# A change to a kernel

A Trainium2 kernel in raw Bass. Each change is traced through the code before it is run; then its result is given, and at the end why.

## The inputs

From the reference program:

~~~python
kernel_name = 'mk_adj_ffn_d1_adj_r2_4bbfc5'
~~~

The reference program's inputs, by name, type and shape:

~~~text
x: float32 [10000, 128]
adj: float32 [10000, 10000]
L0_gnn_item_feat: float32 [10000, 128]
L0_gnn_W_item: float32 [128, 128]
L0_gnn_b_item: float32 [128]
L0_gnn_W_user: float32 [128, 128]
L0_gnn_b_user: float32 [128]
L0_ffn_gate_w: float32 [128, 8]
L0_ffn_gate_b: float32 [8]
L0_ffn_w1: float32 [8, 128, 512]
L0_ffn_b1: float32 [8, 512]
L0_ffn_w2: float32 [8, 512, 128]
L0_ffn_b2: float32 [8, 128]
~~~

## The kernel

This version passes the check below. Parts that the changes do not touch are left out, as marked.

~~~python
from contextlib import ExitStack
import concourse.bass as bass
from concourse import mybir
ALU = mybir.AluOpType
ACT = mybir.ActivationFunctionType
AX = mybir.AxisListType
F32 = mybir.dt.float32
F32R = mybir.dt.float32r
U32 = mybir.dt.uint32
HID = 128
USERS = 10000
ITEMS = 10000
TILES = 4
TP = 125
BLOCK = TILES * TP
BLOCKS = USERS // BLOCK
FULL = ITEMS // 128
REM = ITEMS - FULL * 128
PACK = 3 * REM
CHUNKS = FULL + 1
SIZES = [4] * 19 + [3]
GROUPS = len(SIZES)
FIRST = [sum(SIZES[:g]) for g in range(GROUPS)]
# ... lines 24 to 26 left out
PER_RAW = GROUPS // RAW
PEEL = 4
COUNTED = BLOCKS - 3
EARLY = 2
assert sum(SIZES) == CHUNKS and GMAX <= 4 and BLOCKS * BLOCK == USERS
EXPERTS = 8
FF = 512
FC = FF // 128
CAP = -(-5 * USERS // (4 * EXPERTS))
WHOLE = ((4, 124), (3, 124), (3, 124), (3, 114))
RANK_UNITS = (WHOLE,) * 6 + (((4, 124), (3, 124), (3, 124), (2, 125)), ((4, 122), (4, 122), (3, 102)))
UNIT_SHAPE = [shape for units in RANK_UNITS for shape in units]
UNITS = len(UNIT_SHAPE)
RANK_AT = [sum(len(units) for units in RANK_UNITS[:r]) for r in range(EXPERTS + 1)]
RANK = [r for r, units in enumerate(RANK_UNITS) for _ in units]
UNIT_AT = [sum(t * p for t, p in units[:k]) for units in RANK_UNITS for k in range(len(units))]
UNIT_END = [at + t * p for at, (t, p) in zip(UNIT_AT, UNIT_SHAPE)]
UNIT = max(t * p for t, p in UNIT_SHAPE)
UNITS_E = len(WHOLE)
# ... lines 46 to 58 stand in the diff
HM_RING = 2
REC = 132
C_GATE, C_RSTD, C_NB, C_TOK = 128, 129, 130, 131
NO_TOKEN = 16384
assert COUNTED * BLOCK > EXPERTS * UNIT_END[EARLY - 1]
BEYOND = 1.0e6
ALL_OF_17 = (BLOCKS // 2 - 1) * TILES * 16
ALL_LANDED = BLOCKS // 2 * TILES * 16
EPS = 1e-5
CLIP = 1.0e4
W2 = FC * HID + FC + 1
COLS = {}
# ... lines 71 to 83 stand in the diff
            return ctx.enter_context(nc.sbuf_tensor(name, shape, dt))
        def sem(name):
            return ctx.enter_context(nc.semaphore(name))
        cst_at = -(-nc.sbuf_base // 32) * 32
        cst = sb("cst", [128, NCONST])
        w_user_lo = nc.alloc_sbuf_tensor_at("w_user_lo", [128, HID], F32R, offset=cst_at + 4 * COLS["w_user"][0])
        tri = nc.alloc_sbuf_tensor_at("tri", [TP, TP], F32R, offset=cst_at + 4 * COLS["tri"][0])
        w_user_hi = sb("w_user_hi", [128, HID], F32R)
        def const(name, rows=128):
            a, b = COLS[name]
            return cst[0:rows, a:b]
        ident = const("ident")
        turn_w = cst[:, COLS["ident"][0]:COLS["gate_w"][1]]
        h_hi = sb("h_hi", [128, CHUNKS * HID], F32R)
        h_at = nc.sbuf_base
        h_lo = sb("h_lo", [128, CHUNKS * HID], F32R)
        h_raw = nc.alloc_sbuf_tensor_at("h_raw", [128, CHUNKS * HID], F32, offset=h_at)
        raw_at = nc.sbuf_base
# ... lines 102 to 108 stand in the diff
        rows = sb("rows", [TP, TILES, HID])
        xlT_lo = nc.alloc_sbuf_tensor_at("xlT_lo", [128, BLOCK], F32R, offset=rows_at)
        cols_at = -(-nc.sbuf_base // 32) * 32
        colsT = sb("colsT", [128, BLOCK])
        xlT_hi = nc.alloc_sbuf_tensor_at("xlT_hi", [128, BLOCK], F32R, offset=cols_at)
        gnn = sb("gnn", [128, BLOCK])
        w_item, b_item = gnn[:, 0:HID], gnn[:, HID:2 * HID]
        late = sb("late", [128, 2 * TILES * REC])
# ... lines 117 to 142 left out
        place = sb("place", [TP, TILES, EXPERTS])
        placed = sb("placed", [TP, TILES, EXPERTS])
        pos1 = sb("pos1", [TP, TILES])
        drop = sb("drop", [TP, TILES])
        slotf = sb("slotf", [TP, TILES])
        slot = sb("slot", [TP, 2, TILES], U32)
        tok = sb("tok", [TP, 2, TILES])
# ... lines 150 to 162 stand in the diff
        def tail(rows, ring, *shape):
            n = 1
            for s in shape:
                n *= s
            a = tail_at[0]
            tail_at[0] += ring * n
            assert tail_at[0] <= RAW * GMAX * BLOCK
# ... lines 170 to 175 left out
        weight_slots = -(-tail_at[0] // (GMAX * BLOCK))
        recq = tail(TP, BODY, 4, REC)
        x2q = tail(TP, 2, 4, HID)
        early_slots = -(-tail_at[0] // (GMAX * BLOCK))
# ... lines 180 to 182 left out
        SORT_AT = 16 * HID
        w1_hi, w1_lo = in_h_lo(SORT_AT, FF), in_h_lo(SORT_AT + 2 * FF, FF)
        x2q_hi, x2q_lo = in_h_lo(SORT_AT + 4 * FF, UNIT), in_h_lo(SORT_AT + 4 * FF + 2 * UNIT, UNIT)
        FFN_HIGH = (SORT_AT + 4 * FF + 4 * UNIT - 1) // (GMAX * HID) + 1
        assert FFN_HIGH <= GROUPS - HI_RING
        yT = tail(128, YT_RING, UNIT)
        y, ypos, yneg, ymask = (tail(TP, 1, 4 * HID) for _ in range(4))
# ... lines 190 to 197 stand in the diff
        _, ps_x, _, ps_h0, ps_h1 = bank[2:7]
        TURN = HID + EXPERTS
        ps_turn, ps_turn_last = ([t[0:TP, a:a + 2 * TURN].rearrange("p (j c) -> p j c", j=2) for t, a in pair]
                                 for pair in (((bank[2], 0), (bank[4], 0)),
                                              ((bank[6], 0), (bank[7], 2 * EXPERTS))))
        ps_count = bank[7][0:TP, 0:EXPERTS]
        ps_total = bank[7][0:TP, EXPERTS:2 * EXPERTS]
        ps_h = [ps_h0, ps_h1]
# ... lines 206 to 217 stand in the diff
        items_loaded = [sem(f"items_loaded{i}") for i in range(2)]
        h_product = sem("h_product")
        h_biased = sem("h_biased")
        h_hi_ready = sem("h_hi_ready")
        h_lo_ready = sem("h_lo_ready")
        h_packed = sem("h_packed")
        raw_loaded = [sem(f"raw_loaded{i}") for i in range(RAW)]
        hi_ready = sem("hi_ready")
        lo_ready = sem("lo_ready")
        hi_used = sem("hi_used")
# ... lines 228 to 246 left out
        x1_ready = sem("x1_ready")
        var_ready = sem("var_ready")
        rstd_ready = sem("rstd_ready")
        norm_ready = sem("norm_ready")
        shifted = sem("shifted")
        exp_done = sem("exp_done")
        run_ready = sem("run_ready")
# ... lines 254 to 260 stand in the diff
        w2_loaded = [sem(f"w2_loaded{i}") for i in range(2)]
        recq_loaded = [sem(f"recq_loaded{i}") for i in range(BODY)]
        x2q_ready = sem("x2q_ready")
        x2q_turned = sem("x2q_turned")
        x2q_hi_ready = sem("x2q_hi_ready")
        x2q_lo_ready = sem("x2q_lo_ready")
        w1_hi_ready = sem("w1_hi_ready")
# ... lines 268 to 281 left out
        class Chain:
            def __init__(self, eng, s, per):
                self.eng, self.s, self.per, self.n, self.base = eng, s, per, 0, 0
            def round(self, r):
                assert self.n in (0, self.per), (self.n, self.per)
                self.n, self.base = 0, r * self.per
            def did(self, ins):
                ins.then_inc(self.s, 1)
                self.n += 1
            def link(self, ins):
                self.did(ins)
                self.eng.wait_ge(self.s, self.base + self.n)
        def blocks(eng, body):
            for i in range(PEEL // 2):
                for q in range(2):
                    body(i, q)
            with eng.Fori(PEEL // 2, BLOCKS // 2 - 1) as i:
# ... lines 299 to 307 left out
        def is_last(b, of=1):
            return isinstance(b, int) and b >= BLOCKS - of
# ... lines 310 to 317 left out
        def group_cols(g):
            return SIZES[g] * BLOCK
        def full_cols(g):
            return (SIZES[g] - (g == GROUPS - 1)) * BLOCK
        def loads(b, g):
            extra = 1 if g % RAW == (GROUPS - 1) % RAW else 0
            return (b * (PER_RAW + extra) + g // RAW + 1 + (1 if g == GROUPS - 1 else 0)) * 16
# ... lines 325 to 327 left out
        def wait_on_pool(pool, s, n, cell=0):
            pool.wait_ge(s, n)
            return nc.gpsimd.tensor_tensor(carrier_pool[:, cell:cell + 1], one[:, 0:1], one[:, 0:1], ALU.add)
        block = ctx.enter_context(nc.Block())
        @block.sync
        def _(sp):
            def load_items(g):
# ... lines 335 to 338 left out
                sp.dma_start(items[:, g % 2, 0:b - a], items_t[:, a:b]).then_inc(items_loaded[g % 2], 16)
            def body(i, q):
                b = i * 2 + q
                fixed = isinstance(b, int)
                for g in range(GROUPS):
                    if not fixed or b > 0 or g >= RAW:
                        sp.wait_ge(lo_used, b * GROUPS + g - RAW + 1)
                    last = g == GROUPS - 1
                    n = (SIZES[g] - last) * BLOCK
                    a = FIRST[g] * BLOCK
                    adj_b = adj_m[b] if fixed else adj_m[bass.ds(b, 1), :, :].rearrange("o p n -> (o p) n")
                    sp.dma_start(raw[:, g % RAW, 0:n], adj_b[:, a:a + n],
                                 max_dma_last_dim=16384).then_inc(raw_loaded[g % RAW], 16)
                    if fixed and b == 1 and g == 2:
                        pack_h()
                    if last:
                        rem_b = adj_r[b] if fixed else adj_r[bass.ds(b, 1), :, :].rearrange("o p n -> (o p) n")
                        sp.dma_start(raw[0:PACK, g % RAW, n:n + BLOCK], rem_b).then_inc(raw_loaded[g % RAW], 16)
                    if fixed and b == 0 and g + 2 < GROUPS:
                        load_items(g + 2)
            def pack_h():
                sp.wait_ge(set_up, 8)
                sp.wait_ge(h_lo_ready, GROUPS)
# ... lines 362 to 364 left out
            sp.dma_start(cst[:, :], consts).then_inc(consts_loaded, 16)
            sp.dma_start(gnn[:, 0:2 * HID], item_consts).then_inc(consts_loaded, 16)
# ... lines 367 to 374 left out
            def load_w1(r):
                w1_e = w1[bass.ds(expert[r], 1), :, :].rearrange("o p n -> (o p) n")
# ... lines 377 to 379 left out
            def load_w2(r):
                w2_e = w2[bass.ds(expert[r], 1), :, :].rearrange("o p n -> (o p) n")
# ... lines 382 to 384 left out
            def load_rec(n):
                at, t = expert[RANK[n]] * SLOTS_E + UNIT_AT[n], tiles(n)
# ... lines 387 to 397 left out
                sp.dma_start(recq[0:slot_rows(n), n % BODY, 0:t, :].rearrange("p j c -> p (j c)"),
                             rec_d[bass.ds(at, unit_cols(n)), :].rearrange("(p j) c -> p (j c)", j=t)
                             ).then_inc(recq_loaded[n % BODY], 16)
            def store_last_x1():
                sp.wait_ge(x1_ready, BLOCKS)
                sp.dma_start(out[(BLOCKS - 1) * BLOCK:USERS, :].rearrange("(p j) d -> p j d", j=TILES),
                             rec[:, 1, :, 0:HID]).then_inc(stored, 16)
            sp.wait_ge(lo_used, (BLOCKS - 1) * GROUPS + RAW + weight_slots)
            load_w1(0)
            load_w2(0)
            sp.wait_ge(lo_used, (BLOCKS - 1) * GROUPS + RAW + early_slots)
            for n in range(UNITS):
                r, k = RANK[n], n - RANK_AT[RANK[n]]
                if n == UNITS_E:
                    store_last_x1()
                    sp.wait_ge(order_ready, 2)
                    expert.append(sp.value_load(order_rest[0:1, 1:2], min_val=0, max_val=EXPERTS - 1))
# ... lines 415 to 419 left out
                if n == UNITS_E:
                    load_w2(1)
                    expert.extend(sp.value_load(order_rest[0:1, m:m + 1], min_val=0, max_val=EXPERTS - 1)
# ... lines 423 to 434 left out
        def _(act):
            x_rows = x.rearrange("(r j) d -> r (j d)", j=TILES)
            parts = ((0, 112), (112, TP))
            def load_x(i, q):
                b = i * 2 + q
                for lo, hi in parts:
                    act.dma_start(xb[lo:hi, :, :].rearrange("p j d -> p (j d)"),
# ... lines 442 to 447 stand in the diff
                m = n - HID if g == GROUPS - 1 else n
                last = nc.scalar.copy(h_hi[:, a:a + m], h_raw[:, a:a + m])
                if m < n:
                    last = nc.scalar.copy(h_hi[0:REM, a + m:a + n], h_raw[0:REM, a + m:a + n])
                last.then_inc(h_hi_ready, 1)
            def high(b, g):
                act.wait_ge(raw_loaded[g % RAW], loads(b, g))
                if not isinstance(b, int) or b > 0 or g >= HI_RING:
                    act.wait_ge(hi_used, b * GROUPS + g - HI_RING + 1)
                    act.wait_ge(lo_ready, b * GROUPS + g - HI_RING + 1)
                if g == HI_RING - 1 and (not isinstance(b, int) or b > 0):
                    act.wait_ge(lo_used, b * GROUPS)
# ... lines 460 to 464 left out
            def take_gnn(n, q):
                act.wait_ge(lo_used, (n + 1) * GROUPS)
                if not isinstance(n, int) or n > 0:
                    act.wait_ge(x1_turned, n)
                nc.scalar.activation(gnn[:, 0:BLOCK], acc[q][:, 0:BLOCK], ACT.Relu,
                                     bias=const("b_user")).then_inc(gnn_ready, 1)
            def take_x1(n, q, pairs):
# ... lines 472 to 475 left out
                for half, turned in enumerate(ps_turn_last if is_last(n) else ps_turn):
# ... lines 477 to 486 left out
            def take_xl(b):
# ... lines 488 to 490 left out
                nc.scalar.copy(xlT_hi[:, :], ps_x[:, 0:BLOCK]).then_inc(xlT_ready, 1)
            def exps(m):
                act.wait_ge(shifted, m + 1)
                nc.scalar.activation(ex[:, :, :], lgm[:, :, :], ACT.Exp).then_inc(exp_done, 1)
            def body(i, q):
                b = i * 2 + q
# ... lines 497 to 502 stand in the diff
                        take_gnn(b - 1, 1 - q)
                    if g == 6:
                        normalize_x(b)
                    if g == 7 and (not fixed or b > 1):
                        exps(b - 2)
                    if g == 8 and not is_last(b):
                        act.wait_ge(xl_ready, b + 1)
                        load_x(i + q, 1 - q)
                    if g == 6 and is_last(b):
                        take_x1(b - 1, 0, i + q - 1)
                    if g == 10 and (not fixed or 0 < b < BLOCKS - 1):
                        take_x1(b - 1, 1 - q, i + q - 1)
                    if g == 11 and is_last(b):
# ... lines 516 to 518 left out
                    if g == 13:
                        if not fixed or b > 0:
# ... lines 521 to 524 left out
            nc.scalar.copy(w_user_hi[:, :], const("w_user")).then_inc(w_user_hi_ready, 1)
# ... lines 526 to 597 left out
                    take_mid(at - LAG_MID)
                if has(at, LAG_Y, 3):
                    take_y(at - LAG_Y)
            steps(act, step)
        @block.vector
        def _(dve):
            v = nc.vector
# ... lines 605 to 611 stand in the diff
            gate_b = const("gate_b", TP).rearrange("p (j e) -> p j e", j=TILES)
            def each(t):
                return t[:, :].unsqueeze(2).broadcast_to([TP, TILES, EXPERTS])
            def h_bias(g):
                dve.wait_ge(h_product, g + 1)
                n, a = SIZES[g], FIRST[g] * HID
                m = n - 1 if g == GROUPS - 1 else n
                last = v.tensor_tensor(h_raw[:, a:a + m * HID].rearrange("p (c d) -> p c d", d=HID),
                                       ps_h[g % 2][:, 0:m * HID].rearrange("p (c d) -> p c d", d=HID),
                                       b_item.unsqueeze(1).broadcast_to([128, m, HID]), ALU.add)
                if m < n:
                    last = v.tensor_tensor(h_raw[0:REM, a + m * HID:a + n * HID], ps_h[g % 2][0:REM, m * HID:n * HID],
                                           b_item[0:REM, :], ALU.add)
                last.then_inc(h_biased, 1)
            def h_low(g):
                dve.wait_ge(h_hi_ready, g + 1)
                a, n = FIRST[g] * HID, SIZES[g] * HID
                m = n - HID if g == GROUPS - 1 else n
                last = v.tensor_tensor(h_lo[:, a:a + m], h_raw[:, a:a + m], h_hi[:, a:a + m].bitcast(F32), ALU.subtract)
                if m < n:
                    last = v.tensor_tensor(h_lo[0:REM, a + m:a + n], h_raw[0:REM, a + m:a + n],
                                           h_hi[0:REM, a + m:a + n].bitcast(F32), ALU.subtract)
                last.then_inc(h_lo_ready, 1)
            def low(b, g):
                dve.wait_ge(hi_ready, b * GROUPS + g + 1)
# ... lines 637 to 643 left out
            def variance(rows_of, stats, means, out_var, own_chain, done):
                for j in range(TILES):
                    last = v.bn_stats(stats[:, j, :], rows_of[:, j, 0:HID])
                own_chain.did(last)
# ... lines 648 to 650 left out
                own_chain.link(last)
                v.tensor_scalar(out_var[:, :].unsqueeze(2), means[:, :, 1:2], EPS, None,
                                ALU.add).then_inc(done, 1)
            def x_variance(i, q):
                b = i * 2 + q
                x_chain.round(b)
                dve.wait_ge(x_loaded[q], (i + 1) * 32)
                variance(xb[:, :, :], xst, xmv, xve, x_chain, x_var)
            def x_offset(b):
# ... lines 660 to 662 left out
                v.scalar_tensor_tensor(out=xnb[:, :].unsqueeze(2), in0=xmv[:, :, 0:1], scalar=-1.0,
                                       in1=xrs[:, :].unsqueeze(2), op0=ALU.mult,
                                       op1=ALU.mult).then_inc(x_norm, 1)
            def xl_low(b):
                dve.wait_ge(xlT_ready, b + 1)
                v.tensor_tensor(xlT_lo[:, :], ps_x[:, 0:BLOCK], xlT_hi[:, :].bitcast(F32),
                                ALU.subtract).then_inc(xlT_lo_ready, 1)
            def add_x(n):
                dve.wait_ge(gnn_ready, n + 1)
                dve.wait_ge(xT_loaded, (n + 1) * 16)
                v.tensor_tensor(gnn[:, :], gnn[:, :], xT[:, :], ALU.add).then_inc(x1T_ready, 1)
            def x1_variance(n, q):
                x1_chain.round(n)
                dve.wait_ge(x1_ready, n + 1)
                variance(rec[:, q, :, :], st, mv, ve, x1_chain, var_ready)
            def x1_offset(n, q):
                dve.wait_ge(rstd_ready, n + 1)
                v.scalar_tensor_tensor(out=rec[:, q, :, C_NB:C_NB + 1], in0=mv[:, :, 0:1], scalar=-1.0,
                                       in1=rec[:, q, :, C_RSTD:C_RSTD + 1], op0=ALU.mult,
                                       op1=ALU.mult).then_inc(norm_ready, 1)
            def choose(n, q):
                chain.round(n)
                dve.wait_ge(x1_ready, n + 1)
                dve.wait_ge(rstd_ready, n + 1)
                for half, turned in enumerate(ps_turn_last if is_last(n) else ps_turn):
                    pair = slice(2 * half, 2 * half + 2)
                    chain.link(v.tensor_tensor(lg[:, pair, :], turned[:, :, HID:TURN],
                                               rec[:, q, pair, C_RSTD:C_RSTD + 1].broadcast_to([TP, 2, EXPERTS]),
                                               ALU.mult))
                chain.link(v.tensor_tensor(lg[:, :, :], lg[:, :, :], gate_b, ALU.add))
                chain.did(v.tensor_scalar(tok[:, :, :], tok[:, :, :], float(BLOCK), None, ALU.add))
                chain.link(v.tensor_reduce(mx[:, :], lg[:, :, :], AX.X, ALU.max))
                v.tensor_tensor(lgm[:, :, :], lg[:, :, :], each(mx), ALU.subtract).then_inc(shifted, 1)
            def pick(n):
                dve.wait_ge(shifted, n + 1)
                chain.link(v.scalar_tensor_tensor(out=wmask[:, :, :], in0=lgm[:, :, :], scalar=0.0, in1=rev,
                                                  op0=ALU.is_ge, op1=ALU.mult))
                chain.link(v.tensor_reduce(best[:, :], wmask[:, :, :], AX.X, ALU.max))
                chain.link(v.tensor_tensor(oh[:, :, :], rev, each(best), ALU.is_equal))
                chain.did(v.tensor_copy(run[:, 0, :], oh[:, 0, :]))
# ... lines 703 to 729 stand in the diff
            def by_place(t):
                return t.unsqueeze(2).broadcast_to([1, EXPERTS, EXPERTS])
            def scratch_at(at):
                def scratch(n):
                    at[0] += n
                    return h_raw[0:1, at[0] - n:at[0]]
                return scratch
            def note_landed(link, kept, late_unit, n):
                link(v.tensor_scalar(late_unit, const("unit_end", 1), kept, None, ALU.is_gt))
                v.tensor_scalar(landed_at[:, n:n + UNITS_E], late_unit, float(TILES * 16),
                                float(ALL_OF_17), ALU.mult, ALU.add).then_inc(order_ready, 1)
            def find_first():
                first_chain.round(0)
# ... lines 743 to 746 left out
                dve.wait_ge(hi_used, (BLOCKS - 1) * GROUPS + 5)
                first_chain.link(v.scalar_tensor_tensor(out=key, in0=cut[0:1, :], scalar=float(2 * EXPERTS),
                                                        in1=number, op0=ALU.mult, op1=ALU.add))
                first_chain.link(v.tensor_tensor(more, by_place(key), by_expert(key), ALU.is_ge))
                first_chain.link(v.tensor_reduce(rank, more, AX.X, ALU.add))
                first_chain.link(v.tensor_scalar(leads, rank, float(EXPERTS), None, ALU.is_equal))
                first_chain.did(v.tensor_scalar(lead[:, :], leads, BEYOND, None, ALU.mult))
                first_chain.did(v.tensor_tensor(of_e, leads, number, ALU.mult))
                first_chain.link(v.tensor_tensor(of_n, leads, cut[0:1, :], ALU.mult))
                first_chain.did(v.tensor_reduce(placed_e, of_e, AX.X, ALU.add))
                first_chain.link(v.tensor_reduce(kept, of_n, AX.X, ALU.add))
                first_chain.did(v.tensor_scalar(order[:, 0:1], placed_e, -1.0, float(EXPERTS), ALU.mult, ALU.add))
                note_landed(first_chain.link, kept, scratch(UNITS_E), 0)
            def find_rest():
                rest_chain.round(0)
                scratch = scratch_at([0])
                kept_e, key, rank, placed_e, of_n = (scratch(EXPERTS) for _ in range(5))
                kept = scratch(1)
# ... lines 765 to 772 stand in the diff
                rest_chain.link(v.tensor_tensor(key, key, lead[:, :], ALU.add))
                rest_chain.link(v.tensor_tensor(more, by_place(key), by_expert(key), ALU.is_ge))
                rest_chain.link(v.tensor_reduce(rank, more, AX.X, ALU.add))
                rest_chain.link(v.tensor_tensor(here, by_expert(rank), by_place(number), ALU.is_equal))
                rest_chain.did(v.tensor_tensor(of_e, here, by_expert(number), ALU.mult))
                rest_chain.link(v.tensor_tensor(of_n, here[:, 1, :], cut[0:1, :], ALU.mult))
                rest_chain.did(v.tensor_reduce(placed_e, of_e, AX.X, ALU.add))
                rest_chain.link(v.tensor_reduce(kept, of_n, AX.X, ALU.add))
                rest_chain.did(v.tensor_scalar(order_rest, placed_e, -1.0, float(EXPERTS), ALU.mult, ALU.add))
                note_landed(rest_chain.link, kept, scratch(UNITS_E), UNITS_E)
            def assign(n, q):
                dve.wait_ge(count_done, n + 1)
                dve.wait_ge(run_ready, n + 1)
                chain.link(v.tensor_tensor(place[:, :, :], run[:, :, :].bitcast(F32),
                                           ps_count.unsqueeze(1).broadcast_to([TP, TILES, EXPERTS]), ALU.add))
                chain.link(v.tensor_tensor(placed[:, :, :], place[:, :, :], oh[:, :, :], ALU.mult))
                chain.link(v.tensor_reduce(pos1[:, :], placed[:, :, :], AX.X, ALU.add))
            def settle(n, q):
                chain.did(v.tensor_scalar(over[:, :], pos1[:, :], float(CAP), None, ALU.is_gt))
                chain.did(v.tensor_scalar(base[:, :], best[:, :], -float(SLOTS_E), float(SLOTS - 1),
                                          ALU.mult, ALU.add))
                chain.did(v.tensor_tensor(counts[:, :], counts[:, :].bitcast(F32), run[:, 3, :].bitcast(F32), ALU.add))
                dve.wait_ge(exp_done, n + 1)
                chain.did(v.tensor_reduce(exs[:, :], ex[:, :, :], AX.X, ALU.add))
                chain.link(v.tensor_scalar(rec[:, q, :, C_TOK:C_TOK + 1].bitcast(U32), tok[:, 0, :].unsqueeze(2),
                                           0.0, None, ALU.add))
                chain.did(v.scalar_tensor_tensor(out=drop[:, :], in0=pos1[:, :], scalar=0.5, in1=over[:, :],
                                                 op0=ALU.is_lt, op1=ALU.max))
                chain.did(v.tensor_tensor(slotf[:, :], base[:, :], pos1[:, :], ALU.add))
                chain.link(v.reciprocal(rec[:, q, :, C_GATE:C_GATE + 1], exs[:, :].unsqueeze(2)))
                chain.did(v.scalar_tensor_tensor(out=kept_out[:, q, :], in0=drop[:, :], scalar=-BEYOND,
                                                 in1=tok[:, 1, :], op0=ALU.mult, op1=ALU.add))
                v.scalar_tensor_tensor(out=slot[:, q, :], in0=drop[:, :], scalar=BEYOND,
                                       in1=slotf[:, :], op0=ALU.mult, op1=ALU.add).then_inc(slots_ready, 1)
            def body(i, q):
                b = i * 2 + q
                fixed = isinstance(b, int)
                for g in range(GROUPS):
                    low(b, g)
                    if fixed and b == 0 and g + 1 < GROUPS:
                        h_low(g + 1)
                    if fixed and b == 0 and g + 2 < GROUPS:
                        h_bias(g + 2)
                    if g == 1:
                        x_offset(b)
                    if g == 2 and (not fixed or b > 1):
                        choose(b - 2, q)
                    if g == 3 and (not fixed or b > 1):
                        pick(b - 2)
                    if is_last(b):
                        if g == 4:
# ... lines 824 to 830 stand in the diff
                        if g == 10:
                            pick(b - 1)
                        if g == 11:
                            find_first()
                        if g == 12:
                            assign(b - 1, 0)
                            settle(b - 1, 0)
                    if g == 7 and (not fixed or b > 1):
                        assign(b - 2, q)
                    if g == 8 and (not fixed or b > 1):
                        settle(b - 2, q)
                    if g == 5 and (not fixed or 0 < b < BLOCKS - 1):
                        add_x(b - 1)
# ... lines 844 to 850 stand in the diff
                        xl_low(b)
                    if g == 17 and (not fixed or b < BLOCKS - 1):
                        x_variance(i + q, 1 - q)
                    if g == 19 and fixed and b == 0:
                        dve.wait_ge(h_product, GROUPS)
                        v.memset(rec[:, :, :, :], 0.0)
            v.memset(one[:, :], 1.0).then_inc(set_up, 1)
            v.memset(neghalf[:, :], -0.5).then_inc(set_up, 1)
            dve.wait_ge(consts_loaded, 32)
            v.tensor_copy(tok[:, :, :].rearrange("p a j -> p (a j)"), const("tok", TP)).then_inc(set_up, 1)
            v.tensor_scalar(counts[:, :], const("gate_b", TP)[:, 0:EXPERTS], 0.0, None, ALU.mult).then_inc(set_up, 1)
            v.tensor_copy(tri[:, :], const("tri", TP)).then_inc(set_up, 1)
# ... lines 863 to 865 left out
            v.tensor_tensor(w_user_lo[:, :], const("w_user"), w_user_hi[:, :].bitcast(F32),
                            ALU.subtract).then_inc(w_user_lo_ready, 1)
            for lo, hi in ((32, 64), (64, 128)):
                v.tensor_scalar(h_hi[lo:hi, FULL * HID:CHUNKS * HID], ident[lo:hi, :], 0.0, None,
                                ALU.mult).then_inc(set_up, 1)
            v.memset(colsT[:, 0:HID], 1.0 / HID).then_inc(gate_mean_set, 1)
            dve.wait_ge(gate_mean_done, 1)
            v.tensor_tensor(const("gate_w"), const("gate_w"), ps_x[:, 0:EXPERTS], ALU.subtract).then_inc(gate_centred, 1)
# ... lines 874 to 888 left out
            def gate_and_add(n):
# ... lines 890 to 894 left out
                mask = mask.bitcast(U32)
                if n > 0:
                    dve.wait_ge(yout_ready, n)
                v.tensor_tensor(yf.rearrange("p (j d) -> p j d", j=t),
                                ps_out[0:p, 0:d].rearrange("p (j d) -> p j d", j=t),
                                recq[0:p, r, 0:t, C_GATE:C_GATE + 1].broadcast_to([p, t, HID]),
                                ALU.mult).then_inc(y_gated, 1)
# ... lines 902 to 904 left out
                v.tensor_scalar(mask, yf, 0.0, 0.0, ALU.mult, ALU.not_equal).then_inc(y_parts, 1)
                dve.wait_ge(y_parts, n * 3 + 1)
                v.tensor_tensor(pos, pos, neg, ALU.add).then_inc(y_parts, 1)
# ... lines 908 to 912 left out
                v.tensor_scalar(tokq[0:p, u, 0:t].unsqueeze(2).bitcast(U32), recq[0:p, r, 0:t, C_TOK:C_TOK + 1].bitcast(U32),
                                0, None, ALU.add)
                v.tensor_tensor(yout[0:p, u, 0:t, :], yf.rearrange("p (j d) -> p j d", j=t), recq[0:p, r, 0:t, 0:HID],
                                ALU.add).then_inc(yout_ready, 1)
# ... lines 917 to 942 left out
        def _(pool):
# ... lines 944 to 953 left out
            def scatter(m, q):
                wait_on_pool(pool, slots_ready, m + 1, q)
                for j in range(TILES):
                    p.indirect_dma_start(rec_d, bass.IndirectOffsetOnAxis(ap=slot[:, q, j:j + 1], axis=0),
                                         rec[:, q, j, :], None, bounds_check=SLOTS - 1,
                                         oob_is_err=False).then_inc(scattered[q], 16)
            def pass_on(q):
                for j in range(TILES):
# ... lines 962 to 1011 stand in the diff
                pool.wait_ge(yout_ready, n + 1)
                for j in range(tiles(n)):
                    p.indirect_dma_start(out, bass.IndirectOffsetOnAxis(
                        ap=tokq[0:slot_rows(n), n % YRING, j:j + 1].bitcast(U32), axis=0),
                        yout[0:slot_rows(n), n % YRING, j, :], None, bounds_check=USERS - 1,
                        oob_is_err=False).then_inc(sent[n % YRING], 16)
        @block.tensor
        def _(pe):
# ... lines 1020 to 1029 left out
            def high_part(b, q, g):
                fixed = isinstance(b, int)
                if fixed and b == 0:
                    pe.wait_ge(h_hi_ready, g + 1)
                    pe.wait_ge(h_lo_ready, g + 1)
                elif g == 0 and (not fixed or b > 1):
                    pe.wait_ge(gnn_ready, b - 1)
                pe.wait_ge(hi_ready, b * GROUPS + g + 1)
                for c in range(min(SIZES[g], FULL - FIRST[g])):
                    k = FIRST[g] + c
                    a = a_hi[:, g % HI_RING, c * BLOCK:(c + 1) * BLOCK]
                    nc.tensor.matmul(acc[q][:, 0:BLOCK], h_hi[:, k * HID:(k + 1) * HID], a,
                                     start=(k == 0), stop=False)
                    last = nc.tensor.matmul(acc[q][:, 0:BLOCK], h_lo[:, k * HID:(k + 1) * HID], a,
                                            start=False, stop=False)
                last.then_inc(hi_used, 1)
            def low_part(b, q, g):
                pe.wait_ge(lo_ready, b * GROUPS + g + 1)
                for c in range(min(SIZES[g], FULL - FIRST[g])):
                    k = FIRST[g] + c
                    last = nc.tensor.matmul(acc[q][:, 0:BLOCK], h_hi[:, k * HID:(k + 1) * HID],
                                            a_lo[:, g % RAW, c * BLOCK:(c + 1) * BLOCK],
                                            start=False, stop=False)
                if g == GROUPS - 1:
# ... lines 1054 to 1056 left out
                    last = nc.tensor.matmul(acc[q][:, 0:BLOCK], h_hi[:, FULL * HID:CHUNKS * HID],
                                            a_hi[:, g % HI_RING, c * BLOCK:(c + 1) * BLOCK],
# ... lines 1059 to 1067 left out
            def users(b, q):
                pe.wait_ge(xlT_lo_ready, b + 1)
                nc.tensor.matmul(acc[q][:, 0:BLOCK], w_user_hi[:, :], xlT_hi[:, :], start=False, stop=False)
                nc.tensor.matmul(acc[q][:, 0:BLOCK], w_user_lo[:, :], xlT_hi[:, :], start=False, stop=False)
                nc.tensor.matmul(acc[q][:, 0:BLOCK], w_user_hi[:, :], xlT_lo[:, :], start=False,
                                 stop=False).then_inc(users_done, 1)
            def turn_x1(n):
# ... lines 1075 to 1078 left out
                turned = ps_turn_last if is_last(n) else ps_turn
# ... lines 1080 to 1087 left out
            def total(m):
                pe.wait_ge(run_ready, m + 1)
                nc.tensor.matmul(ps_total, ones, run[:, 3, :], start=True, stop=False)
                nc.tensor.matmul(ps_total, ones, counts[:, :], start=False, stop=True).then_inc(total_done, 1)
            def body(i, q):
                b = i * 2 + q
                fixed = isinstance(b, int)
                for g in range(GROUPS):
                    if fixed and b == 0 and g + 2 < GROUPS:
# ... lines 1097 to 1100 left out
                    elif not fixed or b > 0:
                        low_part(b - 1, 1 - q, GROUPS - 1)
                    if g == 4 and (not fixed or b > 1):
                        if fixed and b == BLOCKS - 2:
                            total(b - 2)
                        count(b - 2)
                    if g == (3 if is_last(b) else 5) and (not fixed or b > 0):
# ... lines 1108 to 1112 left out
                    if is_last(b):
                        if g == 10:
                            count(b - 1)
                        if g >= GROUPS - EARLY:
                            turn_slots(g - GROUPS + EARLY)
# ... lines 1118 to 1161 left out
            nc.tensor.matmul(ps_x[:, 0:EXPERTS], colsT[:, 0:HID], const("gate_w"), start=True,
# ... lines 1163 to 1167 left out
            low_part(BLOCKS - 1, 1, GROUPS - 1)
# ... lines 1169 to 1198 left out
def kernel(x, adj, L0_gnn_item_feat, L0_gnn_W_item, L0_gnn_b_item, L0_gnn_W_user, L0_gnn_b_user,
           L0_ffn_gate_w, L0_ffn_gate_b, L0_ffn_w1, L0_ffn_b1, L0_ffn_w2, L0_ffn_b2):
    import numpy as np
    import concourse.bacc as bacc
    from concourse.bass_utils import run_bass_kernel_spmd
    adj_t = np.asarray(adj).reshape(BLOCKS, TP, TILES, ITEMS).transpose(0, 3, 2, 1)
    adj_m = np.ascontiguousarray(
        adj_t[:, :FULL * 128].reshape(BLOCKS, FULL, 128, TILES, TP).transpose(0, 2, 1, 3, 4)
    ).reshape(BLOCKS, 128, FULL * BLOCK)
    adj_r = np.tile(adj_t[:, FULL * 128:].reshape(BLOCKS, REM, BLOCK), (1, 3, 1))
    consts = np.zeros((128, NCONST), np.float32)
    def put(name, a):
        lo, hi = COLS[name]
        consts[:a.shape[0], lo:hi] = a
    q = np.arange(TP)
    put("ident", np.eye(128, dtype=np.float32))
    put("tri", (q[:, None] < q[None, :]).astype(np.float32))
    put("rev", np.tile((EXPERTS - np.arange(EXPERTS)).astype(np.float32), (TP, TILES)))
    tok = q[:, None] * TILES + np.arange(TILES)[None, :] - BLOCK
    put("tok", np.concatenate([tok, tok + BEYOND], axis=1).astype(np.float32))
    put("w_user", np.asarray(L0_gnn_W_user).T)
# ... lines 1220 to 1234 stand in the diff
        "items_t": np.ascontiguousarray(np.asarray(L0_gnn_item_feat).T),
        "x": np.ascontiguousarray(np.asarray(x)),
        "x_t": np.ascontiguousarray(np.asarray(x).reshape(BLOCKS, TP, TILES, HID).transpose(0, 3, 2, 1)
                                    ).reshape(BLOCKS, HID, BLOCK),
        "consts": consts,
        "item_consts": np.concatenate([np.asarray(L0_gnn_W_item).T, np.tile(np.asarray(L0_gnn_b_item), (128, 1))],
                                      axis=1),
        "w1": np.ascontiguousarray(np.asarray(L0_ffn_w1)),
        "w2": np.concatenate([
# ... lines 1244 to 1249 stand in the diff
           for name, a in arrays.items()]
    rec_d = nc.dram_tensor("records", (SLOTS, REC), F32, kind="Internal").ap()
    out = nc.dram_tensor("out", (USERS, HID), F32, kind="ExternalOutput").ap()
    build(nc, *aps, rec_d, out)
    r = run_bass_kernel_spmd(nc, [arrays], core_ids=[0])
    return r.results[0]["out"]
~~~

## The check

Each version is built for the chip and then run in the instruction-level simulator with its race detector on. The run must end, and the outputs must be finite and agree with the reference within bounds. A version can fail by a data race, a semaphore race, a deadlock, NaN or inf, wrong values, a read of memory that it has not written, or a refusal by the build. The simulator fills memory that was never written with NaN and refuses most reads of bytes that still belong to an earlier tile.

## Change 1, to the kernel above

~~~diff
--- before.py
+++ after.py
@@ -46,13 +46,12 @@
 LEAST_FIRST = -(-COUNTED * BLOCK // EXPERTS)
 MOST = [CAP] + [min(CAP, (USERS - LEAST_FIRST) // r) for r in range(1, EXPERTS)]
 assert all(UNIT_END[RANK_AT[r + 1] - 1] >= MOST[r] for r in range(EXPERTS)) and UNIT <= 512
-RUN = 14
-RUNS = 120
-SLOTS_E = RUNS * RUN
-assert SLOTS_E >= max(UNIT_END)
+BLANKS = 8
+BLANK = -(-max(UNIT_END) // (2 * BLANKS)) * 2
+SLOTS_E = BLANKS * BLANK
 SLOTS = EXPERTS * SLOTS_E
-EDGE = EXPERTS * RUN
-assert max(RUNS, EDGE) <= TP
+BLANK_AT = {(1, 1): 0, (1, 7): 1, (1, 13): 2, (2, 2): 3, (2, 9): 4, (2, 16): 5, (3, 2): 6, (3, 9): 7}
+assert 3 * BLANK >= BLOCK and 6 * BLANK >= 2 * BLOCK and BLANKS * BLANK >= 3 * BLOCK
 BODY = 8
 LAG_IN, LAG_MID, LAG_Y, LAG_OUT = 1, 2, 3, 4
 YRING = YT_RING = 4
@@ -71,13 +70,12 @@
 _at = 0
 for _name, _n in (("ident", HID), ("gate_w", EXPERTS), ("w_user", HID), ("tri", TP), ("rev", TILES * EXPERTS), ("tok", 2 * TILES),
                   ("gate_b", TILES * EXPERTS),
-                  ("run_at", 1), ("run_no", EXPERTS), ("edge_of", EXPERTS),
-                  ("starts", RUNS), ("edge_no", 1), ("edge_at", 1), ("b_user", 1),
+                  ("b_user", 1),
                   ("unit_end", UNITS_E)):
     COLS[_name] = (_at, _at + _n)
     _at += _n
 NCONST = _at
-def build(nc, adj_m, adj_r, items_t, x, x_t, consts, item_consts, w1, w2, rec_d, out):
+def build(nc, adj_m, adj_r, items_t, x, x_t, consts, item_consts, w1, w2, blank, rec_d, out):
     ctx = ExitStack()
     with ctx:
         def sb(name, shape, dt=F32):
@@ -102,7 +100,6 @@
         raw = sb("raw", [128, RAW, GMAX * BLOCK])
         a_lo = nc.alloc_sbuf_tensor_at("a_lo", [128, RAW, GMAX * BLOCK], F32R, offset=raw_at)
         a_hi = sb("a_hi", [128, HI_RING, GMAX * BLOCK], F32R)
-        zeros = h_raw[:, 0:RUN * REC]
         xb = sb("xb", [TP, TILES, HID])
         xT = sb("xT", [128, BLOCK])
         rows_at = -(-nc.sbuf_base // 32) * 32
@@ -150,13 +147,6 @@
         kept_out = sb("kept_out", [TP, 2, TILES], U32)
         over = sb("over", [TP, TILES])
         cut = sb("cut", [TP, EXPERTS])
-        used = sb("used", [RUNS, EXPERTS])
-        clear_runs = sb("clear_runs", [RUNS, EXPERTS], U32)
-        cut_of = sb("cut_of", [EDGE, EXPERTS])
-        begun = h_raw[0:EDGE, RUN * REC:RUN * REC + RUNS]
-        edge, runs_begun, edge_no, edge_slot, taken = (sb(name, [EDGE, 1]) for name in
-                                                       ("edge", "runs_begun", "edge_no", "edge_slot", "taken"))
-        clear_edge = sb("clear_edge", [EDGE, 1], U32)
         base = sb("base", [TP, TILES])
         tail_at = [0]
         rawf = raw[:, :, :].rearrange("p r n -> p (r n)")
@@ -190,8 +180,8 @@
         yout = tail(TP, YRING, 4, HID)
         tokq = tail(TP, YRING, 4)
         order = sb("order", [1, 1], U32)
-        order_rest = clear_runs[0:1, :]
-        lead = used[0:1, :]
+        order_rest = sb("order_rest", [1, EXPERTS], U32)[:, :]
+        lead = sb("lead", [1, EXPERTS])
         landed_at = sb("landed_at", [1, BODY], U32)
         bank = [ctx.enter_context(nc.psum_tensor(f"bank{i}", [128, 512], F32)) for i in range(8)]
         acc = bank[0:2]
@@ -206,12 +196,8 @@
         ps_mid = [bank[0], bank[2], bank[3], bank[1]]
         ps_in, ps_y, ps_out = bank[4], bank[5], bank[6]
         consts_loaded = sem("consts_loaded")
-        zeros_set = sem("zeros_set")
         total_done = sem("total_done")
-        clear_runs_ready = sem("clear_runs_ready")
-        clear_edge_ready = sem("clear_edge_ready")
-        runs_cleared = sem("runs_cleared")
-        edges_cleared = sem("edges_cleared")
+        blanked = [sem(f"blanked{i}") for i in range(3)]
         scattered = [sem(f"scattered{i}") for i in range(2)]
         passed_on = [sem(f"passed_on{i}") for i in range(2)]
         set_up = sem("set_up")
@@ -254,7 +240,7 @@
         count_done = sem("count_done")
         slots_ready = sem("slots_ready")
         dve_chain = sem("dve_chain")
-        dve_unused_chain = sem("dve_unused_chain")
+        dve_kept_chain = sem("dve_kept_chain")
         x_chain_done = sem("x_chain_done")
         x1_chain_done = sem("x1_chain_done")
         w1_loaded = [sem(f"w1_loaded{i}") for i in range(2)]
@@ -442,6 +428,10 @@
                                   x_rows[bass.ds(b * TP + lo, hi - lo), :]).then_inc(x_loaded[q], 16)
             def load_xT(b):
                 act.dma_start(xT[:, :], x_t[bass.ds(b, 1), :, :].rearrange("o p n -> (o p) n")).then_inc(xT_loaded, 16)
+            def lay_blank(k, done):
+                slots = rec_d.rearrange("(e r) c -> e r c", e=EXPERTS)[:, k * BLANK:(k + 1) * BLANK, :]
+                act.dma_start(slots.rearrange("e (h r) c -> e h (r c)", h=2),
+                              blank.rearrange("e (h r) c -> e h (r c)", h=2)).then_inc(done, 16)
             def h_high(g):
                 act.wait_ge(h_biased, g + 1)
                 a, n = FIRST[g] * HID, SIZES[g] * HID
@@ -497,6 +487,8 @@
                 fixed = isinstance(b, int)
                 for g in range(GROUPS):
                     high(b, g)
+                    if fixed and (b, g) in BLANK_AT:
+                        lay_blank(BLANK_AT[b, g], blanked[b - 1])
                     if fixed and b == 0 and g + 1 < GROUPS:
                         h_high(g + 1)
                     if g == 4 and (not fixed or b > 0):
@@ -605,7 +597,7 @@
             chain = Chain(dve, dve_chain, 23)
             x_chain = Chain(dve, x_chain_done, 2)
             x1_chain = Chain(dve, x1_chain_done, 2)
-            unused_chain = Chain(dve, dve_unused_chain, 9)
+            kept_chain = Chain(dve, dve_kept_chain, 1)
             first_chain = Chain(dve, dve_first_chain, 11)
             rest_chain = Chain(dve, dve_rest_chain, 12)
             rev = const("rev", TP).rearrange("p (j e) -> p j e", j=TILES)
@@ -703,27 +695,10 @@
                 chain.link(v.tensor_tensor(run[:, 1, :], oh[:, 0, :], oh[:, 1, :], ALU.add))
                 chain.link(v.tensor_tensor(run[:, 2, :], run[:, 1, :].bitcast(F32), oh[:, 2, :], ALU.add))
                 v.tensor_tensor(run[:, 3, :], run[:, 2, :].bitcast(F32), oh[:, 3, :], ALU.add).then_inc(run_ready, 1)
-            def find_unused():
+            def find_kept():
                 dve.wait_ge(total_done, 1)
-                unused_chain.round(0)
-                unused_chain.link(v.tensor_scalar(cut[:, :], ps_total, float(CAP), None, ALU.min))
-                unused_chain.did(v.tensor_scalar(used[:, :], cut[0:RUNS, :], const("run_at", RUNS), BEYOND,
-                                                 ALU.is_gt, ALU.mult))
-                unused_chain.link(v.tensor_tensor(cut_of[:, :], cut[0:EDGE, :], const("edge_of", EDGE), ALU.mult))
-                unused_chain.link(v.tensor_reduce(edge[:, :], cut_of[:, :], AX.X, ALU.add))
-                v.tensor_tensor(clear_runs[:, :], used[:, :], const("run_no", RUNS),
-                                ALU.add).then_inc(clear_runs_ready, 1)
-            def find_edges():
-                dve.wait_ge(hi_used, (BLOCKS - 1) * GROUPS + 4)
-                unused_chain.link(v.tensor_scalar(begun[:, :], const("starts", EDGE), edge[:, :], None, ALU.is_lt))
-                unused_chain.link(v.tensor_reduce(runs_begun[:, :], begun[:, :], AX.X, ALU.add))
-                unused_chain.did(v.tensor_scalar(edge_no[:, :], runs_begun[:, :], float(RUN), const("edge_no", EDGE),
-                                                 ALU.mult, ALU.add))
-                unused_chain.link(v.tensor_scalar(edge_slot[:, :], runs_begun[:, :], float(RUN),
-                                                  const("edge_at", EDGE), ALU.mult, ALU.add))
-                unused_chain.link(v.tensor_tensor(taken[:, :], edge[:, :], edge_no[:, :], ALU.is_gt))
-                v.scalar_tensor_tensor(out=clear_edge[:, :], in0=taken[:, :], scalar=BEYOND,
-                                       in1=edge_slot[:, :], op0=ALU.mult, op1=ALU.add).then_inc(clear_edge_ready, 1)
+                kept_chain.round(0)
+                kept_chain.link(v.tensor_scalar(cut[:, :], ps_total, float(CAP), None, ALU.min))
             number = rev[0:1, 0, :]
             def by_expert(t):
                 return t.unsqueeze(1).broadcast_to([1, EXPERTS, EXPERTS])
@@ -765,8 +740,6 @@
                 more, here, of_e = (scratch(EXPERTS * EXPERTS).rearrange("p (a b) -> p a b", a=EXPERTS)
                                     for _ in range(3))
                 dve.wait_ge(total_done, 2)
-                dve.wait_ge(runs_cleared, EXPERTS * 16)
-                dve.wait_ge(edges_cleared, 16)
                 rest_chain.link(v.tensor_scalar(kept_e, ps_total[0:1, :], float(CAP), None, ALU.min))
                 rest_chain.link(v.scalar_tensor_tensor(out=key, in0=kept_e, scalar=float(2 * EXPERTS),
                                                        in1=number, op0=ALU.mult, op1=ALU.add))
@@ -824,7 +797,6 @@
                             add_x(b - 1)
                         if g == 6:
                             x1_variance(b - 1, 0)
-                            find_edges()
                         if g == 9:
                             x1_offset(b - 1, 0)
                             choose(b - 1, 0)
@@ -844,7 +816,7 @@
                     if g == 10 and (not fixed or 0 < b < BLOCKS - 1):
                         x1_variance(b - 1, 1 - q)
                     if g == 12 and fixed and b == BLOCKS - 2:
-                        find_unused()
+                        find_kept()
                     if g == 13 and (not fixed or 0 < b < BLOCKS - 1):
                         x1_offset(b - 1, 1 - q)
                     if g == 12:
@@ -962,50 +934,26 @@
                     p.indirect_dma_start(out, bass.IndirectOffsetOnAxis(ap=kept_out[:, q, j:j + 1], axis=0),
                                          rec[:, q, j, 0:HID], None, bounds_check=USERS - 1,
                                          oob_is_err=False).then_inc(passed_on[q], 16)
-            def set_zeros():
-                pool.wait_ge(hi_used, (BLOCKS - 1) * GROUPS + 4)
-                p.memset(zeros[0:TP, :], 0.0).then_inc(zeros_set, 1)
-                pool.wait_ge(zeros_set, 1)
-                p.memset(zeros[0:TP, :].rearrange("p (r c) -> p r c", c=REC)[:, :, C_TOK:C_TOK + 1].bitcast(U32),
-                         NO_TOKEN).then_inc(zeros_set, 1)
-                pool.wait_ge(zeros_set, 2)
-            def clear_edges():
-                pool.wait_ge(clear_edge_ready, 1)
-                p.indirect_dma_start(rec_d, bass.IndirectOffsetOnAxis(ap=clear_edge[:, :], axis=0),
-                                     zeros[0:EDGE, 0:REC], None, bounds_check=SLOTS - 1,
-                                     oob_is_err=False).then_inc(edges_cleared, 16)
-            def clear_slots():
-                pool.wait_ge(clear_runs_ready, 1)
-                for e in range(EXPERTS):
-                    p.indirect_dma_start(rec_d.rearrange("(n r) c -> n (r c)", r=RUN),
-                                         bass.IndirectOffsetOnAxis(ap=clear_runs[:, e:e + 1], axis=0),
-                                         zeros[0:RUNS, :], None, bounds_check=SLOTS // RUN - 1,
-                                         oob_is_err=False).then_inc(runs_cleared, 16)
             def body(i, q):
                 b = i * 2 + q
                 fixed = isinstance(b, int)
                 if not fixed or b > 0:
                     x1_scale(b - 1, 1 - q)
-                if is_last(b):
-                    set_zeros()
-                    clear_slots()
-                    clear_edges()
-                    pool.wait_ge(slots_ready, b - 1)
-                    pass_on(q)
-                    pool.wait_ge(edges_cleared, 16)
-                    pool.wait_ge(runs_cleared, EXPERTS * 16)
+                if fixed and 1 < b < PEEL:
+                    pool.wait_ge(blanked[b - 2], 3 * 16)
                 if not fixed or b > 1:
                     scatter(b - 2, q)
-                if not fixed or 1 < b < BLOCKS - 1:
                     pass_on(q)
+                if fixed and b == PEEL - 1:
+                    pool.wait_ge(blanked[2], 2 * 16)
                 if not fixed or b < BLOCKS - 1:
                     x_scale(b + 1)
             pool.wait_ge(set_up, 8)
             x_scale(0)
             blocks(pool, body)
             scatter(BLOCKS - 2, 0)
+            pass_on(0)
             x1_scale(BLOCKS - 1, 1)
-            pass_on(0)
             scatter(BLOCKS - 1, 1)
             pool.wait_ge(stored, 16)
             for n in range(UNITS):
@@ -1220,15 +1168,10 @@
     put("gate_w", np.asarray(L0_ffn_gate_w))
     put("gate_b", np.tile(np.asarray(L0_ffn_gate_b), (TP, TILES)))
     e = np.arange(EXPERTS)
-    put("run_at", (np.arange(RUNS) * RUN).astype(np.float32)[:, None])
-    put("run_no", (e[None, :] * (SLOTS_E // RUN) + np.arange(RUNS)[:, None]).astype(np.float32))
-    r = np.arange(EDGE)
-    put("edge_of", (r[:, None] // RUN == e[None, :]).astype(np.float32))
-    put("starts", np.tile((np.arange(RUNS) * RUN).astype(np.float32), (EDGE, 1)))
-    put("edge_no", (r % RUN - RUN).astype(np.float32)[:, None])
-    put("edge_at", (r // RUN * SLOTS_E + r % RUN - RUN).astype(np.float32)[:, None])
     put("unit_end", np.minimum(UNIT_END[:UNITS_E], CAP)[None, :].astype(np.float32))
     put("b_user", np.asarray(L0_gnn_b_user).reshape(HID, 1))
+    blank = np.zeros((EXPERTS, BLANK, REC), np.float32)
+    blank.view(np.uint32)[:, :, C_TOK] = NO_TOKEN
     arrays = {
         "adj_m": adj_m,
         "adj_r": adj_r,
@@ -1244,6 +1187,7 @@
             np.asarray(L0_ffn_w2).reshape(EXPERTS, FC, 128, HID).transpose(0, 2, 1, 3).reshape(EXPERTS, 128, FC * HID),
             np.asarray(L0_ffn_b1).reshape(EXPERTS, FC, 128).transpose(0, 2, 1),
             np.asarray(L0_ffn_b2).reshape(EXPERTS, HID, 1)], axis=2),
+        "blank": blank,
     }
     nc = bacc.Bacc("TRN2", target_bir_lowering=False, num_devices=1)
     aps = [nc.dram_tensor(name, a.shape, mybir.dt.from_np(a.dtype), kind="ExternalInput").ap()
~~~

### Trace

1. Hunks in order.
 - Constants: `RUN`, `RUNS`, `EDGE` go; `BLANKS`, `BLANK`, `BLANK_AT` come, and `SLOTS_E` changes.
 - `COLS`: six entries go. `build` gains `blank`.
 - SBUF: `zeros`, `used`, `clear_runs`, `cut_of`, `begun` and the edge tiles go. `order_rest` and `lead` get their own tiles.
 - Semaphores: five go and `blanked[0..2]` come. `dve_kept_chain` replaces `dve_unused_chain`.
 - ACT: `lay_blank` is defined and called in `body`.
 - DVE: `find_kept` replaces `find_unused`, and `find_edges` goes. `find_rest` loses two waits.
 - Pool: the clearing functions go, `blanked` waits come, and `pass_on` moves.
 - Host: the `blank` array is added and the puts are removed.

2. Sizes. CAP = ceil(50000/32) = 1563. A `WHOLE` rank ends at 496+372+372+342 = 1582; the others end at 1490 and 1282. BLANK = ceil(1582/16)*2 = 198, so SLOTS_E = 1584 and SLOTS = 12672. The assert needs 594 >= 500, 1188 >= 1000 and 1584 >= 1500, which all hold. The records read end before 7*1584+1582 = 12670, inside the tensor. `base` is `best * -SLOTS_E + SLOTS - 1` with best = 8-e, so slot = e*1584 + pos1 - 1, exact in fp32. The highest kept slot of an expert is 1562. A dropped token adds 1e6 and exceeds `SLOTS - 1`.

3. Is the blank DMA well formed? The destination is [8, 198, 132] cut from `(e r) c`, then `e (h r) c -> e h (r c)` gives [8, 2, 13068] with contiguous rows of 52272 bytes. The source is [8,198,132] rearranged to the same shape. Both are float32, so no cast, which the Trainium skill (DMA: Bandwidth & Descriptors) ties to the GpSimd queue, and ACT may issue a plain copy. The outer dimension 8 gives 8 engines. Even one descriptor per element would be 8*2*13068/8 = 26136 per engine, below 65,535. The integer 16384 in `C_TOK` is copied as bits. Legal.

4. Do the eight pieces cover everything once? `BLANK_AT` values are 0..7, each once. b=1 gives `blanked[0]` three DMAs, b=2 gives `blanked[1]` three, and b=3 gives `blanked[2]` two. `PEEL` is 4, so b=0..3 are Python integers and all eight keys are reached. In the loop (b=4..17) `fixed` is false, and b=18, 19 are not keys. Pieces 0..7 write rows 0..1583 of every expert. No record stays unwritten.

5. Can a scatter meet a blank still in flight? Pool b=2 runs `pool.wait_ge(blanked[0], 3 * 16)` before `scatter(0, 0)`. Block 0 has positions at most 500, inside pieces 0..2 (594 rows). Pool b=3 waits `blanked[1]` >= 48 before `scatter(1, 1)`, positions at most 1000, inside pieces 0..5 (1188 rows). Then `pool.wait_ge(blanked[2], 2 * 16)` stands before `scatter(2)` at b=4, and Pool issues in order. Later scatters are behind all three waits. Each wait names the semaphore's full total, so the warning about several DMAs in flight on one semaphore does not bite: 48 or 32 cannot be met by partial completions.

6. Would whole-tensor treatment of indirect writes report `scatter(0)` against pieces 3..5? In the kernel that passes, records are loaded after `ALL_OF_17` = 9*64 = 576, while block 18 or 19 may still be scattering elsewhere in `rec_d`. Four scatters of one block also fly together. Overlap judged by tensor would have condemned those already. By actual rows, step 5 keeps the accesses disjoint.

7. Is the read of records ordered after the blanks? The wait in `load_rec` is in omitted lines, but the limits in `landed_at` are counts of `scattered`. A count of 576 includes scatters issued after Pool passed all `blanked` waits. The order from blank to Pool, to scatter, to SP is transitive. Formerly the clears were ordered by the same path, through the Pool waits before `scatter(17)`, for the loads whose awaited count takes in `scatter(17)`.

8. Can Pool's new waits close a cycle? At b=2 Pool waits for ACT at b=1, g=13. Pool has by then finished body(1), including `x_scale(2)`, and `x1_scale(1)`. Of what Pool supplies, ACT b=1 needs only x of block 1. At b=3 Pool waits for ACT b=2, g=16. ACT's `normalize_x(2)` needs `x_scale(2)`, done in body(1). The tight one is `blanked[2]`, which needs ACT b=3, g=9. ACT there needs `normalize_x(3)` at g=6, served by `x_scale(3)` in Pool body(2), and `exps(1)` at g=7, served by DVE `choose(1)`, which needs `rstd_ready` from `x1_scale(1)`, issued by Pool in body(2). None stands after the wait. `x_scale(4)` comes after it and is needed only in b=4. No cycle.

9. Pool order at the end. In b=19, `scatter(17, 1)` carries `wait_on_pool(..., 18, 1)`, the same level as the removed `slots_ready, b - 1`, and `pass_on(1)` follows. After the loop `scatter(18, 0)` waits for 19, then `pass_on(0)`, then `x1_scale(19, 1)`. `passed_on` counts are as before. `kept_out` is written in the DVE chain ahead of the instruction that increments `slots_ready`. Its `did` has no own link, but it precedes on the same DVE queue exactly as formerly; the scatter-then-pass order was already used for blocks 0..16.

10. `find_kept`: `Chain(dve, ..., 1)`, `round(0)` with n=0, one `link` raising to 1 and waiting for 1. `cut` is complete before `find_first` reads it at b=19. `first_chain` keeps its count of 11 and `rest_chain` its 12; removed waits are not counted in either.

11. `find_rest` lost the waits that protected `zeros` and `clear_runs`. Its scratch is `h_raw` from column 0, aliasing `h_lo`. 5*8+1+3*64+4 = 237 columns lie in chunks 0 and 1. Is PE done reading them? `find_first` waited `hi_used >= 19*20+5`, after all of block 19's groups 0..4 read `h_lo` chunks 0..19, and low parts read `h_hi` only. `zeros` has no reader now. That suspicion closes on the `hi_used` wait.

12. New tiles: `order_rest` [1,8] U32 is written by `find_rest` before `order_ready` reaches 2, on which SP waits. `lead` is written in `find_first`, and the next `link` waits past its count before `find_rest` reads it. Both sit at partition 0 with matching shapes.

13. Host: `blank` is the last array and `build` takes it after `w2`. `ident` to `gate_b` keep their columns, so `w_user_lo` and `tri` keep their offsets; `b_user` and `unit_end` are placed and read by name. Blank rows give gate 0 and token 16384 > 9999, so their output rows are skipped. Space shrinks.

14. Forecast: no fault found. The riskiest access is `scatter(0)` beside pieces 3..5 in flight, closed by `pool.wait_ge(blanked[b - 2], 3 * 16)` together with 3*198 >= 500. The residue is the omitted `load_rec` waits and how the builder takes the DRAM-to-DRAM pattern. The change should pass.

Verdict before the run: it passes the check (chance of passing: 88 in 100).

### Result

The version passed the check. It also gave the right result on a Trainium2 chip.

## Why change 1 passed

A near version failed with a semaphore race:

~~~text
SemaphoreRace: Pool (I-4814) waits for semaphore $102 blanked >= 48, which can be met by Activation (I-1307) (incremented it to 16), Activation (I-1341) (incremented it to 32), Activation (I-1375) (incremented it to 48) and also by Activation (I-1375) (incremented it to 48), Activation (I-1415) (incremented it to 64), Activation (I-1459) (incremented it to 80): on hardware the wait may pass after either.
~~~

From that version to this one:

~~~diff
--- before.py
+++ after.py
@@ -198,5 +198,5 @@
         consts_loaded = sem("consts_loaded")
         total_done = sem("total_done")
-        blanked = sem("blanked")
+        blanked = [sem(f"blanked{i}") for i in range(3)]
         scattered = [sem(f"scattered{i}") for i in range(2)]
         passed_on = [sem(f"passed_on{i}") for i in range(2)]
@@ -429,8 +429,8 @@
             def load_xT(b):
                 act.dma_start(xT[:, :], x_t[bass.ds(b, 1), :, :].rearrange("o p n -> (o p) n")).then_inc(xT_loaded, 16)
-            def lay_blank(k):
+            def lay_blank(k, done):
                 slots = rec_d.rearrange("(e r) c -> e r c", e=EXPERTS)[:, k * BLANK:(k + 1) * BLANK, :]
                 act.dma_start(slots.rearrange("e (h r) c -> e h (r c)", h=2),
-                              blank.rearrange("e (h r) c -> e h (r c)", h=2)).then_inc(blanked, 16)
+                              blank.rearrange("e (h r) c -> e h (r c)", h=2)).then_inc(done, 16)
             def h_high(g):
                 act.wait_ge(h_biased, g + 1)
@@ -489,5 +489,5 @@
                     high(b, g)
                     if fixed and (b, g) in BLANK_AT:
-                        lay_blank(BLANK_AT[b, g])
+                        lay_blank(BLANK_AT[b, g], blanked[b - 1])
                     if fixed and b == 0 and g + 1 < GROUPS:
                         h_high(g + 1)
@@ -941,10 +941,10 @@
                     x1_scale(b - 1, 1 - q)
                 if fixed and 1 < b < PEEL:
-                    pool.wait_ge(blanked, (b - 1) * 3 * 16)
+                    pool.wait_ge(blanked[b - 2], 3 * 16)
                 if not fixed or b > 1:
                     scatter(b - 2, q)
                     pass_on(q)
                 if fixed and b == PEEL - 1:
-                    pool.wait_ge(blanked, BLANKS * 16)
+                    pool.wait_ge(blanked[2], 2 * 16)
                 if not fixed or b < BLOCKS - 1:
                     x_scale(b + 1)
~~~

The tightest place is the Pool queue's first scatter into `rec_d` while ACT is still laying blanks. Block 0 needs pieces 0 to 2 landed (3 × 198 = 594 rows against 500).

In the near version one `blanked` took all eight increments and Pool waited for 48. The message says that 48 can be met by I-1307, I-1341 and I-1375, and also by increments of I-1375, I-1415 and I-1459. A DMA's semaphore increment is spread over engines that finish independently, and the Trainium skill (DMA: Bandwidth & Descriptors) warns that two DMAs in flight on one semaphore can fill each other's count. So 48 did not prove that pieces 0 to 2 had landed, and a late blank could then overwrite scattered records (likely; the near version has no chip run shown).

Here `lay_blank(BLANK_AT[b, g], blanked[b - 1])` gives each block of pieces its own semaphore: 3, 3 and 2 DMAs. Each wait, `blanked[b - 2], 3 * 16` and `blanked[2], 2 * 16`, asks for every increment its semaphore ever gets, so no other set can meet it. Coverage also holds: 6 × 198 = 1188 rows against 1000, and all 1584 before `scatter(2)`. The rule comes from the message and the skill page; the counts come from the code.

The trace in hindsight. The forecast was right. Step 5 decided it: it noted that each wait names its semaphore's full total, so "48 or 32 cannot be met by partial completions", which is exactly what the near version lacked. Step 6 inferred from the older kernel how the checker treats indirect writes; the pass shows that no race was reported here, not which model it uses. Step 7 rested on the left-out waits in `load_rec`, and step 9 closed the unlinked `kept_out` write partly on "exactly as formerly". The simulator pass settles that the build takes the DRAM-to-DRAM pattern and that no deadlock arose; the chip run adds one right result. Step 14 ranked first the scatter and the wait at which the near version failed, though it named pieces 3 to 5 in flight, where the danger there is a piece of 0 to 2 that has not landed.

To carry over. When several DMAs that may be in flight together replace an ordered clear, check that each wait's threshold equals all increments its semaphore can have received by then, apart from any ordered after the increments that the wait counts, and that the pieces behind that wait and the waits passed before it cover every row the next write can touch.
